# A change to a kernel

A Trainium2 kernel in Tile for eight cores. Each change is traced through the code before it is run; then its result is given, and at the end why.

## The inputs

From the reference program:

~~~python
kernel_name = 'mk_conv_attn_hybrid_d2_conv_nhwc512_r2_369eb1'
~~~

The reference program's inputs, by name, type and shape, before any split over the cores:

~~~text
x: bfloat16 [8, 32, 32, 256]
L0_conv_w_qkv: bfloat16 [256, 768]
L0_conv_q_gamma: bfloat16 [32]
L0_conv_q_beta: bfloat16 [32]
L0_conv_k_gamma: bfloat16 [32]
L0_conv_k_beta: bfloat16 [32]
L1_attn_w_qkv: bfloat16 [768, 256]
L1_attn_w_agg: bfloat16 [256, 256]
L1_attn_b_agg: bfloat16 [256]
L1_ffn_gate_weight: bfloat16 [1, 256, 8]
L1_ffn_experts: bfloat16 [8, 256, 256]
~~~

## The kernel

This version passes the check below.

~~~python
import contextlib
import ml_dtypes
import numpy as np
import concourse.bass as bass
from concourse import mybir
from concourse.libnrt import get_dma_mask_from_physical, logical_to_physical_core_id
from concourse.libnrt import PhysicalAddress
F32 = mybir.dt.float32
BF = mybir.dt.bfloat16
I32 = mybir.dt.int32
ALU = mybir.AluOpType
ACT = mybir.ActivationFunctionType
AX = mybir.AxisListType
def input_shard_spec():
    return {"x": (("core_a", "core_b", "hbm"), None, None, None)}
def ub(ap, axis, n):
    a = ap.unsqueeze(axis)
    shape = list(a.shape)
    shape[axis] = n
    return a.broadcast_to(shape)
def flat(ap):
    return ap.rearrange("p a b -> p (a b)")
def kernel(tc, ins, outs):
    nc = tc.nc
    bf = ml_dtypes.bfloat16
    x_in = ins["x"]
    out = outs[0]
    eye = np.eye(128, dtype=np.float32)
    cen = np.kron(np.eye(4), np.eye(32) - 1.0 / 32)
    hm = np.kron(np.eye(4), np.ones((32, 1)) / 32)
    g8 = np.kron(np.eye(16), np.ones((8, 8)) / 8)
    blk = np.kron(np.eye(4), np.ones((32, 32)) / 1024)
    eidx_np = np.tile(np.arange(1, 9, dtype=np.float32)[None, None, :], (128, 8, 1)).reshape(128, 64)
    pm = np.stack([(np.arange(128) // 32) % 2 == 0, (np.arange(128) // 32) % 2 == 1], axis=1)
    sel2 = np.zeros((128, 2))
    sel2[32, 0] = 1.0
    sel2[96, 1] = 1.0
    offb = np.full((128, 8), 1e30)
    for t in range(8):
        offb[8 * t : 8 * t + 8, t] = 0.0
    cb_np = np.concatenate([eye, cen, hm, sel2], axis=1).astype(bf)
    cf_np = np.concatenate([g8, blk, eidx_np, eye, offb, pm], axis=1).astype(np.float32)
    shifts = [27, 24, 21, 18, 15, 12, 9]
    offs_np = np.zeros((128, len(shifts), 8, 7), np.int32)
    for i, s in enumerate(shifts):
        offs_np[:, i, :, :] = (np.arange(1, 8) << s)[None, None, :]
    offs_np = offs_np.reshape(128, -1)
    cf_d = nc.inline_tensor(cf_np, "cf_tab")
    cb_d = nc.inline_tensor(cb_np, "cb_tab")
    of_d = nc.inline_tensor(offs_np, "of_tab")
    with contextlib.ExitStack() as st:
        cp = st.enter_context(tc.tile_pool(name="cp", bufs=1))
        wk = st.enter_context(tc.tile_pool(name="wk", bufs=2))
        ep = st.enter_context(tc.tile_pool(name="ep", bufs=3))
        sgp = st.enter_context(tc.tile_pool(name="sgp", bufs=3))
        V, S, P, T = nc.vector, nc.scalar, nc.gpsimd, nc.tensor
        x_sb = cp.tile([128, 8, 256], BF, name="x_sb")
        xv = x_in.rearrange("b h w c -> (b h w c)").rearrange("(p t c) -> p t c", p=128, t=8)
        cb = cp.tile([128, 262], BF, name="cb")
        nc.sync.dma_start(out=x_sb[:, 0:4, :], in_=xv[:, 0:4, :])
        nc.scalar.dma_start(out=cb[:], in_=cb_d[:, :])
        nc.sync.dma_start(out=x_sb[:, 4:8, :], in_=xv[:, 4:8, :])
        S.preload_act_table_set("natural_log_exp_and_others")
        w0 = cp.tile([128, 2, 768], BF, name="w0")
        nc.sync.dma_start(out=w0[:], in_=ins["L0_conv_w_qkv"].rearrange("(k p) e -> p k e", p=128))
        cf = cp.tile([128, 458], F32, name="cf")
        nc.sync.dma_start(out=cf[:], in_=cf_d[:, :])
        ident = cb[:, 0:128]
        cenm = cb[:, 128:256]
        hmask = cb[:, 256:260]
        gavg = cf[:, 0:128]
        blkm = cf[:, 128:256]
        eidx = cf[:, 256:320]
        ident_f = cf[:, 320:448]
        sel2 = cb[:, 260:262]
        pmask = cf[:, 456:458]
        offb = cf[0:64, 448:456]
        gb4 = cp.tile([4, 4, 32], BF, name="gb4")
        for i, k in enumerate(["L0_conv_q_gamma", "L0_conv_q_beta", "L0_conv_k_gamma", "L0_conv_k_beta"]):
            nc.sync.dma_start(out=gb4[i : i + 1, 0, :], in_=ins[k].rearrange("(o p) -> o p", o=1))
        w1n = cp.tile([128, 6, 256], BF, name="w1n")
        wan = cp.tile([128, 2, 256], BF, name="wan")
        P.tensor_copy(out=w1n[0:1, 0, 0:2], in_=w0[0:1, 0, 0:2])
        P.tensor_copy(out=wan[0:1, 0, 0:2], in_=w0[0:1, 0, 0:2])
        nc.sync.dma_start(out=w1n[:], in_=ins["L1_attn_w_qkv"].rearrange("(b p) d -> p b d", p=128))
        nc.sync.dma_start(out=wan[:], in_=ins["L1_attn_w_agg"].rearrange("(b p) d -> p b d", p=128))
        bagg = cp.tile([128, 256], BF, name="bagg")
        nc.sync.dma_start(out=bagg[:], in_=ins["L1_attn_b_agg"][:].partition_broadcast(128))
        gw = cp.tile([128, 2, 8], BF, name="gw")
        nc.sync.dma_start(out=gw[:], in_=ins["L1_ffn_gate_weight"].rearrange("o (k p) e -> p (o k) e", p=128))
        wx = cp.tile([128, 2, 8, 256], BF, name="wx")
        for k in range(2):
            P.tensor_copy(out=wx[0:1, k, 0, 0:2], in_=wan[0:1, 0, 0:2])
            nc.sync.dma_start(out=wx[:, k, :, :], in_=ins["L1_ffn_experts"][:, 128 * k : 128 * k + 128, :].rearrange("e p o -> p e o"))
        offs = cp.tile([128, 7 * 56], I32, name="offs")
        nc.sync.dma_start(out=offs[:], in_=of_d[:, :])
        warm = cp.tile([128, 512], BF, name="warm")
        V.memset(warm[:], 0.0)
        e5 = cp.tile([128, 1], F32, name="e5")
        V.memset(e5[:], 1e-5)
        ones_bf = cp.tile([128, 128], BF, name="ones_bf")
        V.memset(ones_bf[:], 1.0)
        ones_f = cp.tile([128, 128], F32, name="ones_f")
        P.memset(ones_f[:], 1.0)
        vaug = cp.tile([128, 8, 8, 64], BF, name="vaug")
        P.memset(vaug[:, :, :, 32:64], 1.0)
        x1b = cp.tile([128, 8, 256], F32, name="x1b")
        zt = [cp.tile([128, 2, 512], BF, name=f"zt{h}") for h in range(2)]
        w1t = cp.tile([128, 2, 768], BF, name="w1t")
        wat = cp.tile([128, 2, 256], BF, name="wat")
        qt = [[cp.tile([128, 512], BF, name=f"qt{g}{h}") for h in range(2)] for g in range(2)]
        kz = [[[cp.tile([128, 512], BF, name=f"kz{g}{par}{h}") for h in range(2)] for par in range(2)] for g in range(2)]
        def rstd(dst, var, scale=1.0):
            S.activation(out=dst, in_=var, func=ACT.Ln, bias=e5[:], scale=scale)
            S.activation(out=dst, in_=dst, func=ACT.Exp, scale=-0.5)
        lt = st.enter_context(tc.tile_pool(name="lt", bufs=1))
        ps = st.enter_context(tc.tile_pool(name="ps", bufs=2, space=bass.MemoryType.PSUM))
        po = st.enter_context(tc.tile_pool(name="po", bufs=2, space=bass.MemoryType.PSUM))
        pm = st.enter_context(tc.tile_pool(name="pm", bufs=2, space=bass.MemoryType.PSUM))
        def misc(shape, dt, name):
            return pm.tile(shape, dt, name=name, tag="m")
        if True:
            pre = lt
            turn = [0]
            def b1(shape, dt, name):
                turn[0] ^= 1
                if turn[0]:
                    return po.tile(shape, dt, name=name, tag="o")
                return misc(shape, dt, name)
            def b2(shape, dt, name):
                return ps.tile(shape, dt, name=name, tag="s")
            def gp_pad(alloc):
                pad = alloc([128, 512], F32, "pad")
                return pad[:]
            wps = b2([128, 2, 512], F32, "wps")
            def warmup(n, rhs=None, into=None):
                rhs = warm[:] if rhs is None else rhs
                into = wps[:, 0, :] if into is None else into
                for i in range(n):
                    T.matmul(into[:, 0 : rhs.shape[1]], lhsT=warm[:, 0:128], rhs=rhs, start=True, stop=True)
            warmup(8)
            xp = [[b1([128, 512], BF, f"xp{k}{h}") for h in range(2)] for k in range(2)]
            bst = cp.tile([128, 2, 6], F32, name="bst")
            gm0 = cp.tile([128, 2], F32, name="gm0")
            gm1 = cp.tile([128, 2, 2], F32, name="gm1")
            for h in range(2):
                for k in range(2):
                    for t in range(4 * h, 4 * h + 4):
                        T.transpose(out=xp[k][h][:, 128 * (t % 4) : 128 * (t % 4) + 128], in_=x_sb[:, t, 128 * k : 128 * k + 128], identity=ident)
                V.bn_stats(out=bst[:, h, :], in_=xp[0][h][:])
                junk = wk.tile([128, 512], BF, name="junk")
                S.activation(out=junk[:], in_=xp[1][h][:], func=ACT.Square, scale=1.0 / 32, accum_out=gm1[:, h, 1:2])
                junk2 = wk.tile([128, 512], BF, name="junk")
                S.activation(out=junk2[:], in_=xp[1][h][:], func=ACT.Copy, scale=1.0 / 1024, accum_out=gm1[:, h, 0:1])
            V.bn_aggr(out=gm0[:], in_=bst[:])
            V.scalar_tensor_tensor(out=gm0[:, 1:2], in0=gm0[:, 0:1], scalar=gm0[:, 0:1], in1=gm0[:, 1:2], op0=ALU.mult, op1=ALU.add)
            w0t = pre.tile([128, 4, 256], BF, name="w0t")
            w0c = pre.tile([128, 2, 512], BF, name="w0c")
            wtp = b2([128, 4, 256], BF, "wtp")
            for b in range(4):
                for k in range(2):
                    T.transpose(out=wtp[:, b, 128 * k : 128 * k + 128], in_=w0[:, k, 128 * b : 128 * b + 128], identity=ident)
            V.tensor_copy(out=w0t[:, 0:2, :], in_=wtp[:, 0:2, :])
            V.tensor_copy(out=w0t[:, 2:4, :], in_=wtp[:, 2:4, :])
            warmup(4, flat(x_sb[:, 6:8, :]))
            gp = b2([128, 2, 2], F32, "gp")
            T.matmul(gp[:, 0, :], lhsT=gavg, rhs=gm0[:], start=True, stop=True)
            for h in range(2):
                T.matmul(gp[:, 1, :], lhsT=gavg, rhs=gm1[:, h, :], start=h == 0, stop=h == 1)
            wcp = b2([128, 2, 512], F32, "wcp")
            for k in range(2):
                for b in range(4):
                    T.matmul(wcp[:, k, 128 * b : 128 * b + 128], lhsT=w0t[:, b, 128 * k : 128 * k + 128], rhs=cenm, start=True, stop=True)
            gs = cp.tile([128, 2, 2], F32, name="gs")
            V.tensor_copy(out=gs[:], in_=gp[:])
            gvar = cp.tile([128, 2], F32, name="gvar")
            for k in range(2):
                V.scalar_tensor_tensor(out=gvar[:, k : k + 1], in0=gs[:, k, 0:1], scalar=gs[:, k, 0:1], in1=gs[:, k, 1:2], op0=ALU.mult, op1=ALU.subtract)
            V.tensor_scalar(out=gvar[:], in0=gvar[:], scalar1=-1.0, scalar2=0.0, op0=ALU.mult, op1=ALU.max)
            grs = cp.tile([128, 2], F32, name="grs")
            rstd(grs[:], gvar[:])
            gnb = cp.tile([128, 2], F32, name="gnb")
            V.scalar_tensor_tensor(out=gnb[:], in0=gs[:, :, 0], scalar=-1.0, in1=grs[:], op0=ALU.mult, op1=ALU.mult)
            S.activation(out=w0c[:, 0, :], in_=wcp[:, 0, :], func=ACT.Copy)
            S.activation(out=w0c[:, 1, :], in_=wcp[:, 1, :], func=ACT.Copy)
            xn = [[pre.tile([128, 512], BF, name=f"xn{k}{h}") for h in range(2)] for k in range(2)]
            for h in range(2):
                for k in range(2):
                    if (h, k) == (1, 0):
                        S.activation(out=xn[k][h][:], in_=xp[k][h][:], func=ACT.Identity, scale=grs[:, k : k + 1], bias=gnb[:, k : k + 1])
                    else:
                        V.tensor_scalar(out=xn[k][h][:], in0=xp[k][h][:], scalar1=grs[:, k : k + 1], scalar2=gnb[:, k : k + 1], op0=ALU.mult, op1=ALU.add)
            warmup(6, flat(w0t[:, 2:4, :]), into=gp_pad(b1))
            P.tensor_copy(out=gb4[:, 1:4, :], in_=ub(gb4[:, 0, :], 1, 3))
            gbp = b1([128, 4], F32, "gbp")
            T.matmul(gbp[:], lhsT=gb4[:].rearrange("p a b -> p (a b)"), rhs=ident[0:4, 0:4], start=True, stop=True)
            gbf = cp.tile([128, 4], F32, name="gbf")
            V.tensor_copy(out=gbf[:], in_=gbp[:])
            mgk = cp.tile([128, 128], F32, name="mgk")
            P.tensor_scalar(out=mgk[:], in0=blkm, scalar1=gbf[:, 2:3], scalar2=None, op0=ALU.mult)
            mbk = cp.tile([128, 128], F32, name="mbk")
            P.tensor_scalar(out=mbk[:], in0=blkm, scalar1=gbf[:, 3:4], scalar2=None, op0=ALU.mult)
            bqb = cp.tile([128, 128], BF, name="bqb")
            P.tensor_scalar(out=bqb[:], in0=ones_bf[:], scalar1=gbf[:, 1:2], scalar2=None, op0=ALU.mult)
            vv = pre.tile([128, 8, 256], BF, name="vv", tag="E1")
            kr = pre.tile([128, 8, 256], BF, name="kr", tag="E0")
            qc = pre.tile([128, 2, 1024], BF, name="qc", tag="E2")
            qs = pre.tile([128, 2, 1024], BF, name="qs", tag="E3")
            ks = pre.tile([128, 2, 1024], BF, name="ks", tag="K")
            def by_channel(c0, h):
                pp = b1([128, 512], F32, "qp")
                for k in range(2):
                    T.matmul(pp[:], lhsT=w0c[:, k, c0 : c0 + 128], rhs=xn[k][h][:], start=k == 0, stop=k == 1)
                return pp
            for h in range(2):
                for g in range(2):
                    pp = by_channel(256 + 128 * g, h)
                    S.activation(out=ks[:, g, 512 * h : 512 * h + 512], in_=pp[:], func=ACT.Square)
            def variances(dst, sq):
                vp_ = b1([128, 8, 8], F32, "vp_")
                for t in range(8):
                    for g in range(2):
                        T.matmul(vp_[:, t, 4 * g : 4 * g + 4], lhsT=sq[:, g, 128 * t : 128 * t + 128], rhs=hmask, start=True, stop=True)
                rstd(dst[:], vp_[:])
            def kv_step(tp):
                kvp = b2([128, 2, 512], F32, "kvp")
                for j in range(2):
                    t = 2 * tp + j
                    h, o = t // 4, 128 * (t % 4)
                    for k in range(2):
                        T.matmul(kvp[:, j, 0:256], lhsT=xn[k][h][:, o : o + 128], rhs=w0c[:, k, 256:512], start=k == 0, stop=k == 1)
                    for k in range(2):
                        T.matmul(kvp[:, j, 256:512], lhsT=xn[k][h][:, o : o + 128], rhs=w0[:, k, 512:768], start=k == 0, stop=k == 1)
                sl = slice(2 * tp, 2 * tp + 2)
                S.activation(out=vv[:, sl, :], in_=kvp[:, :, 256:512], func=ACT.Copy)
                V.tensor_tensor(
                    out=kr[:, sl, :].rearrange("p t (h d) -> p t h d", d=32),
                    in0=kvp[:, :, 0:256].rearrange("p t (h d) -> p t h d", d=32),
                    in1=ub(krs[:, sl, :], 3, 32),
                    op=ALU.mult,
                )
            def q_step(g, h):
                pp = by_channel(128 * g, h)
                hs = slice(512 * h, 512 * h + 512)
                V.tensor_copy(out=qc[:, g, hs], in_=pp[:])
                S.activation(out=qs[:, g, hs], in_=pp[:], func=ACT.Square)
            krs = cp.tile([128, 8, 8], F32, name="krs")
            q_step(0, 0)
            variances(krs, ks)
            kv_step(0)
            kv_step(1)
            q_step(1, 0)
            kv_step(2)
            kv_step(3)
            q_step(0, 1)
            q_step(1, 1)
            sv = b1([128, 256], F32, "sv")
            for t in range(8):
                T.matmul(sv[:], lhsT=ones_bf[:], rhs=vv[:, t, :], start=t == 0, stop=t == 7)
            svm = cp.tile([128, 2, 128], F32, name="svm")
            V.tensor_tensor(out=svm[:], in0=sv[:].rearrange("p (g e) -> p g e", g=2), in1=ub(mbk[:], 1, 2), op=ALU.mult)
            dp = b2([128, 2, 128], F32, "dp")
            for g in range(2):
                for t in range(8):
                    T.matmul(dp[:, g, :], lhsT=kr[:, t, 128 * g : 128 * g + 128], rhs=vv[:, t, 128 * g : 128 * g + 128], start=t == 0, stop=t == 7)
            bd = cp.tile([128, 2, 128], BF, name="bd")
            bdf = cp.tile([128, 2, 128], F32, name="bdf")
            V.tensor_tensor(out=bdf[:], in0=dp[:], in1=ub(mgk[:], 1, 2), op=ALU.mult)
            V.tensor_tensor(out=bd[:], in0=bdf[:], in1=svm[:], op=ALU.add)
            bdq = cp.tile([128, 2, 128], BF, name="bdq")
            V.tensor_scalar(out=bdq[:], in0=bd[:], scalar1=gbf[:, 0:1], scalar2=None, op0=ALU.mult)
            qrs = cp.tile([128, 8, 8], F32, name="qrs")
            variances(qrs, qs)
            for k in range(2):
                wp = b2([128, 1024], BF, "wp")
                for b in range(6):
                    T.transpose(out=wp[:, 128 * b : 128 * b + 128], in_=w1n[:, b, 128 * k : 128 * k + 128], identity=ident)
                for b in range(2):
                    T.transpose(out=wp[:, 768 + 128 * b : 896 + 128 * b], in_=wan[:, b, 128 * k : 128 * k + 128], identity=ident)
                S.activation(out=w1t[:, k, :], in_=wp[:, 0:768], func=ACT.Copy)
                S.activation(out=wat[:, k, :], in_=wp[:, 768:1024], func=ACT.Copy)
            x1 = pre.tile([128, 8, 256], F32, name="x1", tag="X")
            z1 = pre.tile([128, 8, 256], BF, name="z1")
            st1 = cp.tile([128, 8, 6], F32, name="st1")
            mv1 = cp.tile([128, 8, 2], F32, name="mv1")
            rs1 = cp.tile([128, 8], F32, name="rs1")
            nm1 = cp.tile([128, 8], F32, name="nm1")
            def out_step(tp):
                ox = b2([128, 2, 2, 256], F32, "ox") if tp < 2 else None
                sl = slice(2 * tp, 2 * tp + 2)
                for j in range(2):
                    t = 2 * tp + j
                    if tp < 2:
                        oxa, oxb = ox[:, 0, j, :], ox[:, 1, j, :]
                    else:
                        o1 = misc([128, 2, 256], F32, "o1")
                        oxa, oxb = o1[:, 0, :], o1[:, 1, :]
                    for g in range(2):
                        gsl = slice(128 * g, 128 * g + 128)
                        T.matmul(oxb[:, gsl], lhsT=ident, rhs=x_sb[:, t, gsl], start=True, stop=False)
                        T.matmul(oxb[:, gsl], lhsT=bqb[:], rhs=bd[:, g, :], start=False, stop=True)
                        T.matmul(oxa[:, gsl], lhsT=qc[:, g, 128 * t : 128 * t + 128], rhs=bdq[:, g, :], start=True, stop=True)
                    if tp >= 2:
                        V.tensor_tensor(
                            out=x1[:, t, :].rearrange("p (h d) -> p h d", d=32),
                            in0=oxa.rearrange("p (h d) -> p h d", d=32),
                            in1=ub(qrs[:, t, :], 2, 32),
                            op=ALU.mult,
                        )
                        V.tensor_tensor(out=x1[:, t, :], in0=x1[:, t, :], in1=oxb, op=ALU.add)
                if tp < 2:
                    V.tensor_tensor(
                        out=x1[:, sl, :].rearrange("p t (h d) -> p t h d", d=32),
                        in0=ox[:, 0, :, :].rearrange("p t (h d) -> p t h d", d=32),
                        in1=ub(qrs[:, sl, :], 3, 32),
                        op=ALU.mult,
                    )
                    V.tensor_tensor(out=x1[:, sl, :], in0=x1[:, sl, :], in1=ox[:, 1, :, :], op=ALU.add)
                for t in (2 * tp, 2 * tp + 1):
                    V.bn_stats(out=st1[:, t, :], in_=x1[:, t, :])
                for t in (2 * tp, 2 * tp + 1):
                    V.bn_aggr(out=mv1[:, t, :], in_=st1[:, t, :])
                rstd(rs1[:, sl], mv1[:, sl, 1])
                if tp < 3:
                    V.scalar_tensor_tensor(out=nm1[:, sl], in0=mv1[:, sl, 0], scalar=-1.0, in1=rs1[:, sl], op0=ALU.mult, op1=ALU.mult)
                for t in (2 * tp, 2 * tp + 1):
                    if tp < 3:
                        S.activation(out=z1[:, t, :], in_=x1[:, t, :], func=ACT.Identity, scale=rs1[:, t : t + 1], bias=nm1[:, t : t + 1])
                    else:
                        V.tensor_scalar(out=z1[:, t, :], in0=x1[:, t, :], scalar1=mv1[:, t, 0:1], scalar2=rs1[:, t : t + 1], op0=ALU.subtract, op1=ALU.mult)
                P.tensor_tensor(out=x1b[:, sl, :], in0=x1[:, sl, :], in1=ub(bagg[:], 1, 2), op=ALU.add)
            def proj(b, h):
                pp = misc([128, 512], F32, "pp")
                for k in range(2):
                    T.matmul(pp[:], lhsT=w1t[:, k, 128 * b : 128 * b + 128], rhs=zt[h][:, k, :], start=k == 0, stop=k == 1)
                return pp
            def q_out(g, h, eng):
                pp = proj(g, h)
                if eng is S:
                    S.activation(out=qt[g][h][:], in_=pp[:], func=ACT.Copy)
                else:
                    V.tensor_copy(out=qt[g][h][:], in_=pp[:])
            def k_out(g, h, engs):
                pp = proj(2 + g, h)
                for par in range(2):
                    if engs[par] is S:
                        S.activation(out=kz[g][par][h][:], in_=pp[:], func=ACT.Copy, scale=pmask[:, par : par + 1])
                    else:
                        V.tensor_scalar(out=kz[g][par][h][:], in0=pp[:], scalar1=pmask[:, par : par + 1], scalar2=None, op0=ALU.mult)
            def v_step(tp):
                vp = misc([128, 2, 256], F32, "vp")
                for j in range(2):
                    t = 2 * tp + j
                    for k in range(2):
                        T.matmul(vp[:, j, :], lhsT=zt[t // 4][:, k, 128 * (t % 4) : 128 * (t % 4) + 128], rhs=w1t[:, k, 512:768], start=k == 0, stop=k == 1)
                V.tensor_copy(out=vaug[:, 2 * tp : 2 * tp + 2, :, 0:32], in_=vp[:].rearrange("p t (h d) -> p t h d", d=32))
            def turn1(h, eng):
                zp = misc([128, 2, 512], BF, "zp")
                for j in range(4):
                    for k in range(2):
                        T.transpose(out=zp[:, k, 128 * j : 128 * j + 128], in_=z1[:, 4 * h + j, 128 * k : 128 * k + 128], identity=ident)
                if eng is S:
                    S.activation(out=zt[h][:], in_=zp[:], func=ACT.Copy)
                else:
                    V.tensor_copy(out=zt[h][:], in_=zp[:])
            warmup(6, flat(kr[:, 6:8, :]), into=gp_pad(b1))
            out_step(0)
            out_step(1)
            wq = gp_pad(b1)
            warmup(6, flat(z1[:, 0:2, :]), into=wq)
            turn1(0, S)
            q_out(0, 0, S)
            k_out(0, 0, (S, V))
            v_step(0)
            v_step(1)
            warmup(6, zt[0][:, 0, :], into=wq)
            out_step(2)
            out_step(3)
            turn1(1, V)
            k_out(0, 1, (V, V))
            v_step(2)
            v_step(3)
        sat = [cp.tile([128, 2, 512], BF, name=f"sat{h}") for h in range(2)]
        x2 = lt.tile([128, 8, 256], F32, name="x2", tag="X")
        z2 = lt.tile([128, 8, 256], BF, name="z2", tag="K")
        st2 = cp.tile([128, 8, 6], F32, name="st2")
        mv2 = cp.tile([128, 8, 2], F32, name="mv2")
        rs2 = cp.tile([128, 8], F32, name="rs2")
        nm2 = cp.tile([128, 8], F32, name="nm2")
        z2t = [cp.tile([128, 2, 512], BF, name=f"z2t{h}") for h in range(2)]
        yy = lt.tile([128, 8, 8, 256], BF, name="yy")
        kk = cp.tile([128, 8, 8], F32, name="kk")
        inv_s = float(1.0 / np.sqrt(32.0))
        def scores(qh, g, pr, kt):
            sp = ps.tile([128, 2, 512], F32, name="sp", tag="s")
            for j in range(2):
                r = 64 * j
                T.matmul(
                    sp[:, j, :],
                    lhsT=kz[g][pr][kt // 4][r : r + 64, 128 * (kt % 4) : 128 * (kt % 4) + 128],
                    rhs=qt[g][qh][r : r + 64, :],
                    start=True,
                    stop=True,
                    tile_position=(r, 0),
                )
            return sp
        steps = [(qh, g, pr, kt) for qh in range(2) for g in range(2) for pr in range(2) for kt in range(8)]
        steps[0:16] = [(0, 0, pr, 4 * kh + kt) for kh in range(2) for pr in range(2) for kt in range(4)]
        hooks = [[] for _ in range(80)]
        def normalise(i):
            qh, g, pr, _ = steps[i]
            ov = ovs[qh, g, pr]
            sg = sgp.tile([128, 512], BF, name="sg")
            V.tensor_copy(out=sg[:], in_=ov[:])
            def sums():
                dn = misc([128, 4, 2], F32, "dn")
                for o in range(4):
                    T.matmul(dn[:, o, :], lhsT=sg[:, 128 * o : 128 * o + 128], rhs=sel2, start=True, stop=True)
                rc = wk.tile([128, 4, 2], F32, name="rc")
                V.reciprocal(out=rc[:], in_=dn[:])
                rx = wk.tile([128, 8, 64], BF, name="rx")
                V.tensor_copy(out=rx[:], in_=ub(flat(rc[:]), 2, 64))
                def spread():
                    rb = misc([128, 512], F32, "rb")
                    for o in range(4):
                        T.matmul(rb[:, 128 * o : 128 * o + 128], lhsT=flat(rx[:, 2 * o : 2 * o + 2, :]), rhs=ident, start=True, stop=True)
                    rbs = wk.tile([128, 512], F32, name="rbs")
                    V.tensor_copy(out=rbs[:], in_=rb[:])
                    for j in range(2):
                        r = 32 * (pr + 2 * j)
                        V.tensor_tensor(out=sat[qh][r : r + 32, g, :], in0=ov[64 * j : 64 * j + 32, :], in1=rbs[64 * j : 64 * j + 32, :], op=ALU.mult)
                hooks[i + 4].append(spread)
            hooks[i + 2].append(sums)
        ovs = {}
        def attention():
            sps = [scores(*steps[0]), scores(*steps[1])]
            for i in range(64 + 6):
                if i < 64:
                    qh, g, pr, kt = steps[i]
                    if kt == 0:
                        ov = po.tile([128, 512], F32, name="ov", tag="o")
                        ovs[qh, g, pr] = ov
                    ov = ovs[qh, g, pr]
                    e = ep.tile([128, 2, 512], BF, name="e")
                    S.activation(out=e[:], in_=sps.pop(0)[:], func=ACT.Exp, scale=inv_s)
                    if i + 2 < 64:
                        sps.append(scores(*steps[i + 2]))
                    for j in range(2):
                        h = 4 * g + pr + 2 * j
                        T.matmul(ov[64 * j : 64 * j + 64, :], lhsT=vaug[:, kt, h, :], rhs=e[:, j, :], start=kt == 0, stop=kt == 7, tile_position=(0, 64 * j))
                    if kt == 7:
                        normalise(i)
                for f in hooks[i]:
                    f()
        def agg(qh, tp):
            ap_ = misc([128, 2, 256], F32, "ap_")
            t0 = 4 * qh + 2 * tp
            for j in range(2):
                o = 128 * (2 * tp + j)
                for g in range(2):
                    T.matmul(ap_[:, j, :], lhsT=sat[qh][:, g, o : o + 128], rhs=wat[:, g, :], start=g == 0, stop=g == 1)
            sl = slice(t0, t0 + 2)
            V.tensor_tensor(out=x2[:, sl, :], in0=ap_[:], in1=x1b[:, sl, :], op=ALU.add)
            for t in (t0, t0 + 1):
                V.bn_stats(out=st2[:, t, :], in_=x2[:, t, :])
            for t in (t0, t0 + 1):
                V.bn_aggr(out=mv2[:, t, :], in_=st2[:, t, :])
        def norm2(qh, tp):
            t0 = 4 * qh + 2 * tp
            sl = slice(t0, t0 + 2)
            rstd(rs2[:, sl], mv2[:, sl, 1])
            for t in (t0, t0 + 1):
                if qh == 0 or t == t0:
                    V.tensor_scalar(out=z2[:, t, :], in0=x2[:, t, :], scalar1=mv2[:, t, 0:1], scalar2=rs2[:, t : t + 1], op0=ALU.subtract, op1=ALU.mult)
                else:
                    V.scalar_tensor_tensor(out=nm2[:, t : t + 1], in0=mv2[:, t, 0:1], scalar=-1.0, in1=rs2[:, t : t + 1], op0=ALU.mult, op1=ALU.mult)
                    S.activation(out=z2[:, t, :], in_=x2[:, t, :], func=ACT.Identity, scale=rs2[:, t : t + 1], bias=nm2[:, t : t + 1])
        def turn2(qh):
            zp2 = misc([128, 2, 512], BF, "zp2")
            for j in range(4):
                for k in range(2):
                    T.transpose(out=zp2[:, k, 128 * j : 128 * j + 128], in_=z2[:, 4 * qh + j, 128 * k : 128 * k + 128], identity=ident)
            V.tensor_copy(out=z2t[qh][:], in_=zp2[:])
        def logits(qh):
            lp = misc([128, 4, 8], F32, "lp")
            for j in range(4):
                for k in range(2):
                    T.matmul(lp[:, j, :], lhsT=z2t[qh][:, k, 128 * j : 128 * j + 128], rhs=gw[:, k, :], start=k == 0, stop=k == 1)
            V.tensor_scalar(out=kk[:, 4 * qh : 4 * qh + 4, :], in0=lp[:], scalar1=1e-6, scalar2=None, op0=ALU.max)
        def expert(t, ee, eng):
            qh, j = t // 4, t % 4
            yp = misc([128, 512], F32, "yp")
            for k in range(2):
                T.matmul(yp[:], lhsT=z2t[qh][:, k, 128 * j : 128 * j + 128], rhs=wx[:, k, 2 * ee : 2 * ee + 2, :].rearrange("p e o -> p (e o)"), start=k == 0, stop=k == 1)
            ye = yy[:, t, 2 * ee : 2 * ee + 2, :].rearrange("p e o -> p (e o)")
            if eng is V:
                V.tensor_copy(out=ye, in_=yp[:])
            else:
                S.activation(out=ye, in_=yp[:], func=ACT.Copy)
        hooks[7].append(lambda: k_out(1, 0, (V, V)))
        hooks[9].append(lambda: q_out(1, 0, V))
        hooks[11].append(lambda: k_out(1, 1, (V, V)))
        hooks[19].append(lambda: q_out(0, 1, V))
        hooks[22].append(lambda: q_out(1, 1, V))
        hooks[37].append(lambda: agg(0, 0))
        hooks[38].append(lambda: agg(0, 1))
        hooks[41].append(lambda: norm2(0, 0))
        hooks[42].append(lambda: norm2(0, 1))
        hooks[44].append(lambda: turn2(0))
        hooks[46].append(lambda: logits(0))
        todo = [(t, ee) for t in range(8) for ee in range(4)]
        for i in range(48, 60, 4):
            hooks[i].append(lambda te=todo.pop(0): expert(*te, V))
        with tc.manual_schedule(engines={mybir.EngineType.PE, mybir.EngineType.Activation}):
            attention()
            for tp in range(2):
                agg(1, tp)
                norm2(1, tp)
            turn2(1)
            logits(1)
        late = tc.high_priority(offset=-100000)
        with late:
            for te in todo:
                expert(*te, S)
        with tc.high_priority(offset=20000):
            for it in range(8):
                cs = po.tile([128, 64], F32, name="cs", tag="o")
                T.matmul(cs[:], lhsT=ones_f[:], rhs=kk[:].rearrange("p t e -> p (t e)"), start=True, stop=True)
                c1 = wk.tile([128, 8], F32, name="c1")
                V.tensor_reduce(out=c1[:], in_=cs[:].rearrange("p (t e) -> p e t", e=8), axis=AX.X, op=ALU.add)
                V.reciprocal(out=c1[:], in_=c1[:])
                V.tensor_tensor(out=kk[:], in0=kk[:], in1=ub(c1[:], 1, 8), op=ALU.mult)
                r1 = wk.tile([128, 8], F32, name="r1")
                V.tensor_reduce(out=r1[:], in_=kk[:], axis=AX.X, op=ALU.add)
                V.reciprocal(out=r1[:], in_=r1[:])
                V.tensor_tensor(out=kk[:], in0=kk[:], in1=ub(r1[:], 2, 8), op=ALU.mult)
            thr = cp.tile([128, 8], I32, name="thr")
            V.memset(thr[:], 0)
            for i, sh in enumerate(shifts):
                cand = wk.tile([128, 8, 7], I32, name="cand")
                V.tensor_tensor(out=cand[:], in0=offs[:, 56 * i : 56 * i + 56].rearrange("p (e r) -> p e r", r=7), in1=ub(thr[:], 2, 7), op=ALU.bitwise_or)
                cmp = wk.tile([128, 8, 56], BF, name="cmp")
                V.tensor_tensor(
                    out=cmp[:].rearrange("p t (e r) -> p t e r", r=7),
                    in0=ub(kk[:], 3, 7),
                    in1=ub(cand[:].bitcast(F32), 1, 8),
                    op=ALU.is_ge,
                )
                cn = po.tile([128, 56], F32, name="cn", tag="o")
                for t in range(8):
                    T.matmul(cn[:], lhsT=ones_bf[:], rhs=cmp[:, t, :], start=t == 0, stop=t == 7)
                ge = wk.tile([128, 56], F32, name="ge")
                V.tensor_scalar(out=ge[:], in0=cn[:], scalar1=127.5, scalar2=float(1 << sh), op0=ALU.is_ge, op1=ALU.mult)
                m = wk.tile([128, 8], I32, name="m")
                with nc.allow_low_precision(reason="sums of distinct powers of two are exact"):
                    V.tensor_reduce(out=m[:], in_=ge[:].rearrange("p (e r) -> p e r", r=7), axis=AX.X, op=ALU.add)
                V.tensor_tensor(out=thr[:], in0=thr[:], in1=m[:], op=ALU.bitwise_or)
        sel = cp.tile([128, 8, 8], F32, name="sel")
        V.tensor_tensor(out=sel[:], in0=kk[:], in1=ub(thr[:].bitcast(F32), 1, 8), op=ALU.is_ge)
        val = cp.tile([128, 8, 8], F32, name="val")
        V.tensor_tensor(out=val[:], in0=sel[:], in1=eidx.rearrange("p (t e) -> p t e", e=8), op=ALU.mult)
        mx = cp.tile([128, 8], F32, name="mx")
        V.tensor_reduce(out=mx[:], in_=val[:], axis=AX.X, op=ALU.max)
        V.tensor_tensor(out=sel[:], in0=sel[:], in1=kk[:], op=ALU.mult)
        V.tensor_tensor(out=val[:], in0=val[:], in1=ub(mx[:], 2, 8), op=ALU.is_equal)
        gg = cp.tile([128, 8, 8], F32, name="gg")
        V.tensor_tensor(out=gg[:], in0=sel[:], in1=val[:], op=ALU.mult)
        NP = 4
        TP = 8 // NP
        fin = [cp.tile([128, TP * 256], BF, name=f"fin{i}") for i in range(NP)]
        every = [lt.tile([128, 8, TP * 256], BF, name=f"every{i}", tag=f"E{i}") for i in range(NP)]
        for i in range(NP):
            P.memset(every[i][:], 0.0)
        ov_ = out.rearrange("b h w c -> (b h w c)").rearrange("(r p f) -> p r f", r=8, p=128)
        for t in range(8):
            dg = wk.tile([128, 8, 128], BF, name="dg")
            for e in range(8):
                if e < 5:
                    V.tensor_scalar(out=dg[:, e, :], in0=ident, scalar1=gg[:, t, e : e + 1], scalar2=None, op0=ALU.mult)
                else:
                    S.activation(out=dg[:, e, :], in_=ident, func=ACT.Copy, scale=gg[:, t, e : e + 1])
            fp = po.tile([128, 256], F32, name="fp", tag="o")
            for e in range(8):
                T.matmul(fp[:], lhsT=dg[:, e, :], rhs=yy[:, t, e, :], start=e == 0, stop=e == 7)
            i, o = t // TP, 256 * (t % TP)
            V.tensor_tensor(out=fin[i][:, o : o + 256], in0=fp[:], in1=x2[:, t, :], op=ALU.add)
        with tc.collective(replica_groups=[list(range(8))], shared_outs=[e_[:] for e_ in every], sems=NP) as cc:
            for arm in tc.SwitchCoreId([mybir.EngineType.Pool], n=128):
                rank = arm.logical % 8
                base = arm.logical - rank
                me = int(arm)
                dst = logical_to_physical_core_id(base, arm.node_id_4)
                dpa = PhysicalAddress.from_phys(dst, node_id=arm.node_id_4)
                if rank:
                    mask = get_dma_mask_from_physical(me % 128, dst)
                    for i in range(NP):
                        cc.remote_dma(every[i][:, rank, :], fin[i][:], remote_sem=cc.sems[i], pid=dpa.pnc, routing_id=dpa.rid, dma_engine_mask=mask)
                else:
                    cc.wait_entry_barrier(synchronizes=[])
                    tot = 0
                    for r in range(1, 8):
                        src = logical_to_physical_core_id(base + r, arm.node_id_4)
                        tot += bin(get_dma_mask_from_physical(src, dst)).count("1")
                    for i in range(NP):
                        cc.wait_inc(cc.sems[i], tot, acquire=[every[i][:]])
        w = TP * 256
        for i in range(NP):
            nc.sync.dma_start(out=ov_[:, 0, w * i : w * i + w], in_=fin[i][:])
        for i in range(NP):
            nc.sync.dma_start(out=ov_[:, 1:8, w * i : w * i + w], in_=every[i][:, 1:8, :])
~~~

## The check

Each version is built for the chip and then run in the instruction-level simulator with its race detector on. The run must end, and the outputs must be finite and agree with the reference within bounds. A version can fail by a data race, a semaphore race, a deadlock, NaN or inf, wrong values, a read of memory that it has not written, or a refusal by the build. The simulator fills memory that was never written with NaN and refuses most reads of bytes that still belong to an earlier tile. Tile gives a tile its slot at its first write; tiles of one tag take their slots in the order in which the code first writes them, while other ready work may be reordered; a deadlock over slots is found when the kernel is built.

## Change 1, to the kernel above

~~~diff
--- before.py
+++ after.py
@@ -138,6 +138,8 @@
                 into = wps[:, 0, :] if into is None else into
                 for i in range(n):
                     T.matmul(into[:, 0 : rhs.shape[1]], lhsT=warm[:, 0:128], rhs=rhs, start=True, stop=True)
+            man = tc.manual_schedule(engines={mybir.EngineType.PE})
+            man.__enter__()
             warmup(8)
             xp = [[b1([128, 512], BF, f"xp{k}{h}") for h in range(2)] for k in range(2)]
             bst = cp.tile([128, 2, 6], F32, name="bst")
@@ -156,23 +158,27 @@
             V.scalar_tensor_tensor(out=gm0[:, 1:2], in0=gm0[:, 0:1], scalar=gm0[:, 0:1], in1=gm0[:, 1:2], op0=ALU.mult, op1=ALU.add)
             w0t = pre.tile([128, 4, 256], BF, name="w0t")
             w0c = pre.tile([128, 2, 512], BF, name="w0c")
-            wtp = b2([128, 4, 256], BF, "wtp")
+            wtp_ = b2([128, 2, 1024], BF, "wtp")
+            wtp = wtp_[:, 0, :].rearrange("p (b c) -> p b c", b=4)
+            spare = wtp_[:, 1, :].bitcast(F32)
             for b in range(4):
                 for k in range(2):
                     T.transpose(out=wtp[:, b, 128 * k : 128 * k + 128], in_=w0[:, k, 128 * b : 128 * b + 128], identity=ident)
             V.tensor_copy(out=w0t[:, 0:2, :], in_=wtp[:, 0:2, :])
             V.tensor_copy(out=w0t[:, 2:4, :], in_=wtp[:, 2:4, :])
-            warmup(4, flat(x_sb[:, 6:8, :]))
-            gp = b2([128, 2, 2], F32, "gp")
-            T.matmul(gp[:, 0, :], lhsT=gavg, rhs=gm0[:], start=True, stop=True)
-            for h in range(2):
-                T.matmul(gp[:, 1, :], lhsT=gavg, rhs=gm1[:, h, :], start=h == 0, stop=h == 1)
+            warmup(3, into=spare)
             wcp = b2([128, 2, 512], F32, "wcp")
             for k in range(2):
                 for b in range(4):
                     T.matmul(wcp[:, k, 128 * b : 128 * b + 128], lhsT=w0t[:, b, 128 * k : 128 * k + 128], rhs=cenm, start=True, stop=True)
+            gp_ = b2([128, 2, 512], F32, "gp")
+            gp = gp_[:, 0, 0:4].rearrange("p (a b) -> p a b", a=2)
+            T.matmul(gp[:, 0, :], lhsT=gavg, rhs=gm0[:], start=True, stop=True)
+            for h in range(2):
+                T.matmul(gp[:, 1, :], lhsT=gavg, rhs=gm1[:, h, :], start=h == 0, stop=h == 1)
+            warmup(9, into=gp_[:, 1, :])
             gs = cp.tile([128, 2, 2], F32, name="gs")
-            V.tensor_copy(out=gs[:], in_=gp[:])
+            V.tensor_copy(out=gs[:], in_=gp)
             gvar = cp.tile([128, 2], F32, name="gvar")
             for k in range(2):
                 V.scalar_tensor_tensor(out=gvar[:, k : k + 1], in0=gs[:, k, 0:1], scalar=gs[:, k, 0:1], in1=gs[:, k, 1:2], op0=ALU.mult, op1=ALU.subtract)
@@ -190,7 +196,6 @@
                         S.activation(out=xn[k][h][:], in_=xp[k][h][:], func=ACT.Identity, scale=grs[:, k : k + 1], bias=gnb[:, k : k + 1])
                     else:
                         V.tensor_scalar(out=xn[k][h][:], in0=xp[k][h][:], scalar1=grs[:, k : k + 1], scalar2=gnb[:, k : k + 1], op0=ALU.mult, op1=ALU.add)
-            warmup(6, flat(w0t[:, 2:4, :]), into=gp_pad(b1))
             P.tensor_copy(out=gb4[:, 1:4, :], in_=ub(gb4[:, 0, :], 1, 3))
             gbp = b1([128, 4], F32, "gbp")
             T.matmul(gbp[:], lhsT=gb4[:].rearrange("p a b -> p (a b)"), rhs=ident[0:4, 0:4], start=True, stop=True)
@@ -246,14 +251,14 @@
                 S.activation(out=qs[:, g, hs], in_=pp[:], func=ACT.Square)
             krs = cp.tile([128, 8, 8], F32, name="krs")
             q_step(0, 0)
+            q_step(1, 0)
             variances(krs, ks)
             kv_step(0)
             kv_step(1)
-            q_step(1, 0)
+            q_step(0, 1)
             kv_step(2)
+            q_step(1, 1)
             kv_step(3)
-            q_step(0, 1)
-            q_step(1, 1)
             sv = b1([128, 256], F32, "sv")
             for t in range(8):
                 T.matmul(sv[:], lhsT=ones_bf[:], rhs=vv[:, t, :], start=t == 0, stop=t == 7)
@@ -285,50 +290,36 @@
             mv1 = cp.tile([128, 8, 2], F32, name="mv1")
             rs1 = cp.tile([128, 8], F32, name="rs1")
             nm1 = cp.tile([128, 8], F32, name="nm1")
-            def out_step(tp):
-                ox = b2([128, 2, 2, 256], F32, "ox") if tp < 2 else None
+            def out_mm(t, oxa, oxb):
+                for g in range(2):
+                    gsl = slice(128 * g, 128 * g + 128)
+                    T.matmul(oxb[:, gsl], lhsT=ident, rhs=x_sb[:, t, gsl], start=True, stop=False)
+                    T.matmul(oxb[:, gsl], lhsT=bqb[:], rhs=bd[:, g, :], start=False, stop=True)
+                    T.matmul(oxa[:, gsl], lhsT=qc[:, g, 128 * t : 128 * t + 128], rhs=bdq[:, g, :], start=True, stop=True)
+            def heads(ap):
+                return ap.rearrange("p t (h d) -> p t h d", d=32)
+            def residual(sl, oxa, oxb):
+                V.tensor_tensor(out=heads(x1[:, sl, :]), in0=heads(oxa), in1=ub(qrs[:, sl, :], 3, 32), op=ALU.mult)
+                V.tensor_tensor(out=x1[:, sl, :], in0=x1[:, sl, :], in1=oxb, op=ALU.add)
+                for t in range(sl.start, sl.stop):
+                    V.bn_stats(out=st1[:, t, :], in_=x1[:, t, :])
+                for t in range(sl.start, sl.stop):
+                    V.bn_aggr(out=mv1[:, t, :], in_=st1[:, t, :])
+            def norm1(tp):
                 sl = slice(2 * tp, 2 * tp + 2)
-                for j in range(2):
-                    t = 2 * tp + j
-                    if tp < 2:
-                        oxa, oxb = ox[:, 0, j, :], ox[:, 1, j, :]
-                    else:
-                        o1 = misc([128, 2, 256], F32, "o1")
-                        oxa, oxb = o1[:, 0, :], o1[:, 1, :]
-                    for g in range(2):
-                        gsl = slice(128 * g, 128 * g + 128)
-                        T.matmul(oxb[:, gsl], lhsT=ident, rhs=x_sb[:, t, gsl], start=True, stop=False)
-                        T.matmul(oxb[:, gsl], lhsT=bqb[:], rhs=bd[:, g, :], start=False, stop=True)
-                        T.matmul(oxa[:, gsl], lhsT=qc[:, g, 128 * t : 128 * t + 128], rhs=bdq[:, g, :], start=True, stop=True)
-                    if tp >= 2:
-                        V.tensor_tensor(
-                            out=x1[:, t, :].rearrange("p (h d) -> p h d", d=32),
-                            in0=oxa.rearrange("p (h d) -> p h d", d=32),
-                            in1=ub(qrs[:, t, :], 2, 32),
-                            op=ALU.mult,
-                        )
-                        V.tensor_tensor(out=x1[:, t, :], in0=x1[:, t, :], in1=oxb, op=ALU.add)
+                rstd(rs1[:, sl], mv1[:, sl, 1])
                 if tp < 2:
-                    V.tensor_tensor(
-                        out=x1[:, sl, :].rearrange("p t (h d) -> p t h d", d=32),
-                        in0=ox[:, 0, :, :].rearrange("p t (h d) -> p t h d", d=32),
-                        in1=ub(qrs[:, sl, :], 3, 32),
-                        op=ALU.mult,
-                    )
-                    V.tensor_tensor(out=x1[:, sl, :], in0=x1[:, sl, :], in1=ox[:, 1, :, :], op=ALU.add)
-                for t in (2 * tp, 2 * tp + 1):
-                    V.bn_stats(out=st1[:, t, :], in_=x1[:, t, :])
-                for t in (2 * tp, 2 * tp + 1):
-                    V.bn_aggr(out=mv1[:, t, :], in_=st1[:, t, :])
-                rstd(rs1[:, sl], mv1[:, sl, 1])
-                if tp < 3:
                     V.scalar_tensor_tensor(out=nm1[:, sl], in0=mv1[:, sl, 0], scalar=-1.0, in1=rs1[:, sl], op0=ALU.mult, op1=ALU.mult)
                 for t in (2 * tp, 2 * tp + 1):
-                    if tp < 3:
+                    if tp < 2:
                         S.activation(out=z1[:, t, :], in_=x1[:, t, :], func=ACT.Identity, scale=rs1[:, t : t + 1], bias=nm1[:, t : t + 1])
                     else:
                         V.tensor_scalar(out=z1[:, t, :], in0=x1[:, t, :], scalar1=mv1[:, t, 0:1], scalar2=rs1[:, t : t + 1], op0=ALU.subtract, op1=ALU.mult)
                 P.tensor_tensor(out=x1b[:, sl, :], in0=x1[:, sl, :], in1=ub(bagg[:], 1, 2), op=ALU.add)
+            def out_tile(t):
+                o1 = misc([128, 2, 1, 256], F32, "o1")
+                out_mm(t, o1[:, 0, 0, :], o1[:, 1, 0, :])
+                residual(slice(t, t + 1), o1[:, 0, :, :], o1[:, 1, :, :])
             def proj(b, h):
                 pp = misc([128, 512], F32, "pp")
                 for k in range(2):
@@ -363,23 +354,28 @@
                     S.activation(out=zt[h][:], in_=zp[:], func=ACT.Copy)
                 else:
                     V.tensor_copy(out=zt[h][:], in_=zp[:])
-            warmup(6, flat(kr[:, 6:8, :]), into=gp_pad(b1))
-            out_step(0)
-            out_step(1)
-            wq = gp_pad(b1)
-            warmup(6, flat(z1[:, 0:2, :]), into=wq)
+            oxs = []
+            for tp in range(2):
+                ox = b2([128, 2, 2, 256], F32, "ox")
+                for j in range(2):
+                    out_mm(2 * tp + j, ox[:, 0, j, :], ox[:, 1, j, :])
+                oxs.append(ox)
+            wq = po.tile([128, 512], F32, name="pad", tag="o")
+            warmup(14, into=wq[:])
+            with tc.manual_schedule(engines={mybir.EngineType.DVE}):
+                residual(slice(0, 2), oxs[0][:, 0, :, :], oxs[0][:, 1, :, :])
+                norm1(0)
+                residual(slice(2, 4), oxs[1][:, 0, :, :], oxs[1][:, 1, :, :])
+                norm1(1)
             turn1(0, S)
+            warmup(2, into=wq[:])
             q_out(0, 0, S)
             k_out(0, 0, (S, V))
             v_step(0)
             v_step(1)
-            warmup(6, zt[0][:, 0, :], into=wq)
-            out_step(2)
-            out_step(3)
-            turn1(1, V)
-            k_out(0, 1, (V, V))
-            v_step(2)
-            v_step(3)
+            out_tile(4)
+            out_tile(5)
+            man.__exit__(None, None, None)
         sat = [cp.tile([128, 2, 512], BF, name=f"sat{h}") for h in range(2)]
         x2 = lt.tile([128, 8, 256], F32, name="x2", tag="X")
         z2 = lt.tile([128, 8, 256], BF, name="z2", tag="K")
@@ -497,7 +493,15 @@
                 V.tensor_copy(out=ye, in_=yp[:])
             else:
                 S.activation(out=ye, in_=yp[:], func=ACT.Copy)
-        hooks[7].append(lambda: k_out(1, 0, (V, V)))
+        hooks[0].append(lambda: out_tile(6))
+        hooks[1].append(lambda: out_tile(7))
+        hooks[2].append(lambda: norm1(2))
+        hooks[4].append(lambda: norm1(3))
+        hooks[5].append(lambda: turn1(1, V))
+        hooks[6].append(lambda: k_out(0, 1, (V, V)))
+        hooks[6].append(lambda: v_step(2))
+        hooks[7].append(lambda: v_step(3))
+        hooks[8].append(lambda: k_out(1, 0, (V, V)))
         hooks[9].append(lambda: q_out(1, 0, V))
         hooks[11].append(lambda: k_out(1, 1, (V, V)))
         hooks[19].append(lambda: q_out(0, 1, V))
~~~

### Trace

1. The diff, in order.
 - A manual PE schedule `man` opens before `warmup(8)` and closes after `out_tile(5)`.
 - `wtp_` becomes [128,2,1024] BF (4 KiB, tag "s"), with `wtp` in its first bank and `spare` as an F32 view of its second.
 - `wcp` now precedes `gp_`, which is widened to [128,2,512] F32; warmups go to `spare` and `gp_[:, 1, :]`.
 - The pad before `gbp` is removed, so the o/m alternation of `b1` shifts by one.
 - `q_step` calls are interleaved differently with `kv_step`.
 - `out_step` is split into `out_mm`, `residual`, `norm1`, `out_tile` (`o1`, tag "m").
 - `ox` tiles 0 and 1 are both issued before their readers; `wq` takes tag "o"; a DVE manual block covers `residual`/`norm1` 0 and 1.
 - `out_tile(6)`, `out_tile(7)`, `norm1(2)`, `norm1(3)`, `turn1(1, V)`, `k_out(0, 1)`, `v_step(2)`, `v_step(3)` move into `hooks[0]` to `hooks[7]`; `k_out(1, 0)` moves from hook 7 to hook 8.

2. PSUM space. Tag "s" is 2 x 4096 bytes, "o" 2 x 2048, "m" 2 x 2048: 16384 bytes, exactly 8 banks. The widened `wtp_` is 2 x 1024 x 2 = 4096 bytes and `gp_` is 2 x 512 x 4 = 4096, so neither enlarges the "s" slot. `o1` is 2 x 256 x 4 = 2048, one bank. The sum is unchanged.

3. Do the warmups disturb results in `wtp_` or `gp_`? `spare` is 1024 x 2 / 4 = 512 F32 columns starting at byte 2048 of the tile, a bank of its own. `warmup(9, into=gp_[:, 1, :])` likewise stays out of the bank holding `gp`. The Trainium skill states that a first matmul clears bits only in the 2 KiB bank it writes, so nothing in the first bank is lost. `warm` has 512 columns and each matmul fits one bank.

4. Can the fixed PE order deadlock on "s" early? The order is `wps`, `wtp_`, `wcp`, `gp_`. `wcp` needs `wps` finished, which is PE work before it, and `w0t`, copied by VectorE from `wtp`. `gp_` takes the slot of `wtp_`, freed by those copies and the three warmups. `gm0` and `gm1` come from `xp`, transposed earlier. Every wait points backwards in PE order.

5. Tags "o" and "m". First writes give `xp[0][0]`, `xp[1][0]` to "o" and `xp[0][1]`, `xp[1][1]` to "m". Next comes `gbp`, now on "o"; it waits for an `xn` of h = 0, which needs `grs` and hence `gp`, issued earlier. The `ks` channels then run m, o, m, o; `q_step(0,0)` m; `q_step(1,0)` o; `vp_` m; `q_step(0,1)` o; `q_step(1,1)` m; `sv` o; the second `vp_` m. Each release is by ScalarE or VectorE from inputs already produced. No cycle appears.

6. Are the moved `q_step` reads fed? `xn[k][1]` and `w0c` are traced well before `q_step(0, 1)`, and `krs` is written by `variances(krs, ks)` before `kv_step(0)`. Both hold.

7. `out_mm` runs in `oxb` a start=True, then a start=False matmul for each g, with `oxa` after it. In `o1`, `oxa` and `oxb` share one bank, so the next start clears bits of groups already closed; only bits are cleared, not data. Both `ox` tiles occupy the two "s" slots, and their readers need `qrs`, computed earlier. `wq` has no reader and its last write is `warmup(2, into=wq[:])`, so both "o" slots come free for `ov`.

8. The DVE block: `residual` of 0:2, then `nm1`, which waits for ScalarE's `rs1`, which waits for `mv1` of the same pair. `residual` of 2:4 needs only `oxs[1]`. No wait points forward.

9. The hooks must now produce, in time, what attention reads. In `attention()` iteration i does the exp, then `sps.append(scores(*steps[i + 2]))`, then the `ov` matmuls, and only then `for f in hooks[i]: f()`. `steps[0:16]` is kh outer, pr, kt inner: steps 0-3 are (0,0,0,0..3), steps 4-7 are (0,0,1,0..3), steps 8-11 are (0,0,0,4..7), steps 12-15 are (0,0,1,4..7).

10. First trips: steps 0 and 1 score before the loop, using `kz[0][0][0]` and `qt[0][0]`, written by `k_out(0, 0, (S, V))` and `q_out(0, 0, S)`. At i = 0 to 5, scores 2 to 7 use `kz[0][0][0]` and `kz[0][1][0]`. These are written.

11. At i = 6: does step 8 have its key tile? `scores(0, 0, 0, 4)` takes `lhsT=kz[g][pr][kt // 4]`, which is `kz[0][0][1]`, rows r:r+64, columns 0:128. Its only writer is `k_out(0, 1, (V, V))`. The earlier call was removed, and the new one sits in `hooks[6]`, traced at the end of i = 6, after this matmul. No memset covers the `kz` tiles. So the read precedes the tile's first write in program order. Tile derives dependencies from the traced order, so the later write can only be ordered after the read, never before it; the manual PE order does not move the matmul either. The tile has no written content at that point.

12. The remaining hooks. `vaug` for kt = 4, 5 is read at i = 8 and 9, after `v_step(2)` in hook 6; kt = 6, 7 at i = 10 and 11, after hook 7. `k_out(1, 0)` in hook 8 and `q_out(1, 0)` in hook 9 precede step 16's scores, issued at i = 14. `turn1(1, V)` in hook 5 follows `norm1(2)` and `norm1(3)`. `x1` is finished by hook 4, before `x2` takes tag "X" at hook 37. Only the lookahead of two in `scores` is missed, by one iteration.

13. Weighing. Certain on every schedule is step 8's score matmul reading `kz[0][0][1]` before any write. The natural form is a read of memory that was never written; if it were let through, NaN would follow, or the build could stumble on a tile without a slot. The other places traced close. The forecast is a failure by an unwritten read.

Verdict before the run: it reads memory that it has not written, or goes out of bounds (chance of passing: 4 in 100).

### Result

The version read memory that it had not written, or went out of bounds.

~~~text
concourse.bass_interp.WorkerFailure: Worker process crashed during simulation: 1 (exit code 1), 2 (exit code 1), 3 (exit code 1), 4 (exit code 1), 5 (exit code 1), 6 (exit code 1), 7 (exit code 1), 8 (exit code 1)
Worker 1 raised RuntimeError: Attempt to read data for sbuf tensor kz001_158 (id: 32) accessed memory that's uninitialized
(The other workers' errors are in this exception's `raised`, and on stderr.)
~~~

## Trying a fix

Step 11 found this: `kz001` in the message is `kz[0][0][1]`, read by step 8's scores at i = 6 before `k_out(0, 1, (V, V))` in `hooks[6]`. That call must be traced after `turn1(1, V)` and before i = 6, so the end of `hooks[5]` serves.

~~~diff
--- before.py
+++ after.py
@@ -499,5 +499,5 @@
         hooks[4].append(lambda: norm1(3))
         hooks[5].append(lambda: turn1(1, V))
-        hooks[6].append(lambda: k_out(0, 1, (V, V)))
+        hooks[5].append(lambda: k_out(0, 1, (V, V)))
         hooks[6].append(lambda: v_step(2))
         hooks[7].append(lambda: v_step(3))
~~~

`hooks[5]` now runs `turn1(1, V)`, then `k_out(0, 1, (V, V))`, so both `kz[0][par][1]` tiles are written before i = 6. The fixed PE order meets the projection one iteration earlier, but it waits only for `zt[1]`, itself waiting for `norm1(3)` in hook 4. The order of tag "m" tiles is unchanged and no space is added. Later `kz`, `qt` and `vaug` reads all follow their writers. A hidden schedule fault is the remaining risk. Chance of passing: 93 in 100.

The patched version passed the check.

The run confirms that the moved call cures the unwritten read and that no second fault showed; the patched version was not run on a chip. The forecast's "it waits only for `zt[1]`" is false: the projection also reads `w1t` and needs a free "m" slot. Given up is the PE work of i = 6, step 8's scores and the `ov` matmuls, that lay between `turn1(1, V)` and this projection.

## Why change 1 failed

The deciding rule is Tile's, applied to the printed call order: a later write can only be held behind an earlier read, never moved before it. Before the change, `k_out(0, 1, (V, V))` was called ahead of `attention()`, which protected these lines.

A chip's result would be wrong too (inferred, not run): the matmul would multiply leftover SBUF bytes, and the exponentials for kt = 4 would enter `ov`.

The trace in hindsight. The forecast made before the first run was right, for the right cause. Step 11 decided it, prepared by step 9's order of scores before hooks and by the layout of `steps[0:16]`.

Recounted: 2 x 4096 + 2 x 2048 + 2 x 2048 = 16384 bytes of PSUM; sixteen `b1` calls from `xp[0][0]` to the second `vp_`, ending on "m"; step 16 scored at i = 14. Step 8's "needs only `oxs[1]`" leaves out `qrs`, which `residual` also reads and which step 7 had placed earlier.

Step 13 left open NaN or a refusal by the build; the result settles that the build went through and the simulator stopped at the read. The patched version keeps the other rearrangements.

To carry over. When producers move into per-iteration hooks of a loop that prefetches two steps ahead, check each hook against the iteration that issues the read, and whether hooks run before or after that issue within the iteration.
